# A change to a kernel

A Trainium2 kernel in raw Bass. Each change is traced through the code before it is run; then its result is given, and at the end why.

## The inputs

From the reference program:

~~~python
kernel_name = 'mk_adaln_d1_jaxref_r2_6effe8'
~~~

The reference program's inputs, by name, type and shape:

~~~text
L0_attn_x: float32 [4, 2048, 512]
L0_attn_W_qkv: float32 [512, 1536]
L0_attn_b_qkv: float32 [1536]
L0_attn_W_proj: float32 [512, 512]
L0_attn_b_proj: float32 [512]
L0_ffn_attn_mask: bool [2048, 2048]
L0_ffn_Wg: float32 [512, 16]
L0_ffn_Wq: float32 [16, 512, 64]
L0_ffn_bq: float32 [16, 64]
L0_ffn_Wkv: float32 [16, 512, 128]
L0_ffn_bkv: float32 [16, 128]
L0_ffn_Wo: float32 [16, 64, 512]
L0_ffn_bo: float32 [512]
L0_ffn_ln_g: float32 [512]
L0_ffn_ln_b: float32 [512]
L0_c: float32 [4, 512]
L0_wmod: float32 [512, 3072]
~~~

## The kernel

This version passes the check below. Parts that the changes do not touch are left out, as marked.

~~~python
from contextlib import ExitStack
import concourse.bass as bass
from concourse import mybir
ALU = mybir.AluOpType
ACT = mybir.ActivationFunctionType
AX = mybir.AxisListType
F32 = mybir.dt.float32
F16 = mybir.dt.float16
BF16 = mybir.dt.bfloat16
P = 128
EPS = 1e-5
W_SCALE = 64.0
M_SCALE = 256.0
MASKED = -1e30
def wait_value(count):
    return max(count, 0) if isinstance(count, int) else count
def adaln_block_kernel(nc, x, w_qkv, b_qkv, w_proj, b_proj, ln_g, ln_b, c, w_mod, b_cols, rope, out):
    B, T, C = x.shape
    N_QKV = w_qkv.shape[1]
    HS = 32
    H = C // HS
    HG = P // HS
    NG = H // HG
    KC = C // P
    NT = T // P
    QC = 512
    TPC = QC // P
    NC_ = T // QC
    GW = HG * 3 * HS
    R = 3 * HS
    RM = R + 2
    SCALE = float(HS) ** -0.5
    STEPS = [(cq, kt) for cq in range(NC_) for kt in range(TPC * (cq + 1))]
    UNITS = [(qt, kc) for qt in range(NT) for kc in range(qt // TPC + 1)]
    NS = len(STEPS)
    assert len(UNITS) == NS
    PAIRS = [s for s, (cq, kt) in enumerate(STEPS) if kt < TPC * cq and kt % 2 == 0]
    NP = len(PAIRS)
    LEAVE = {cq: max(i for i, (q, _) in enumerate(STEPS) if q == cq) + 1 for cq in range(NC_ - 1)}
    LEAVE[NC_ - 1] = -1
    FAST = {"leave": 0, 0: 1, 1: 1, 2: 2, 3: 2, "norm": 2, "high": 3, "low": 4, "store": 5}
    LATE = {0: 2, 1: 2, 2: 3, 3: 3, "norm": 3, "high": 4, "low": 4, "store": 5}
    SLOW = {"leave": 0, 0: 1, 1: 2, 2: 3, 3: 4, "norm": 4, "high": 5, "low": 6, "store": 7}
    def leaving(s, stage, own):
        for cq, at in LEAVE.items():
            steps = LATE if cq == NC_ - 1 else FAST if own else SLOW
            if stage in steps and at + steps[stage] == s:
                return cq
        return None
    T0 = (NT - NT // 3 - 1) // 2
    HEAD_AT = {6 + 2 * k: k for k in range(NT)}
    OWN_AT = {start + 2 * k: TPC * cq + k for cq, start in enumerate((12, 20, 31)) for k in range(TPC)}
    FIRST_TAIL = 2
    def tail_at(g, first, last):
        if first:
            return {}
        if g < 2:
            return {s: g * T0 + k for k, s in enumerate((2, 8, 16, 24, 30))}
        if g == (2 if last else 3):
            return {s: 2 * T0 + k for k, s in enumerate((2, 8, 14, 20, 26, 30))}
        return {}
    def head_at(g, last):
        return HEAD_AT if g == 2 and not last else {}
    def own_at(g, last):
        return OWN_AT if g == NG - 1 and last else {}
    def product_load(s, tail, head):
        def width(s):
            cq, kt = STEPS[s]
            return (TPC - max(kt - TPC * cq, 0)) / TPC
        load = 4 * width(s)
        if s > 0:
            load += 4.2 * width(s - 1)
            if STEPS[s - 1][1] >= TPC * STEPS[s - 1][0]:
                load += 4.2 * width(s - 1)
        return load + 4.2 * (s - 3 in PAIRS) + 6 * (s in tail) + 2 * (s in head)
    def vector_load(s, tail, head):
        load = 2.4 * sum(leaving(s, part, False) is not None for part in range(TPC))
        load += sum(c * (s - at in tail) for at, c in ((0, 1.7), (2, 2.2), (4, 4), (6, 2.2), (8, 4)))
        return load + 2.2 * (s + 2 in head)
    def unit_plan(tail, head):
        fits = lambda r: [min(5, max(0, r * product_load(s, tail, head) - vector_load(s, tail, head))) for s in range(NS)]
        r = 0.0
        while sum(fits(r)) < NS * HG:
            r += 0.01
        plan, k, done = [], 0, 0.0
        for room in fits(r):
            done += room
            upto = min(NS * HG, k + 5, int(done + 0.5))
            plan.append([(i // HG, i % HG) for i in range(k, upto)])
            k = upto
        assert k == NS * HG
        return plan
    ot_d = nc.dram_tensor("attn_out_T", (B, P, NG, 2, T), F16, kind="Internal").ap()
    mod_d = nc.dram_tensor("modulation", (B, 8, C), F32, kind="Internal").ap()
    w16_d = nc.dram_tensor("w_qkv_halves", (P, 2, KC, N_QKV), F16, kind="Internal").ap()
    with ExitStack() as ctx:
        def sb(name, shape, dt):
            return ctx.enter_context(nc.sbuf_tensor(name, shape, dt))
        def sem(name):
            return ctx.enter_context(nc.semaphore(name))
        hT = sb("hT", [P, 2, KC, T], F16)
        wg = sb("wg", [P, 2, KC, GW], F16)
        wp16 = sb("wp16", [P, 2, KC, C], F16)
        qk = sb("qk", [P, 2, 2, HG, T], F16)
        v32 = sb("v32", [P, 2, NT, HG * HS], F32)
        prob = sb("prob", [P, 3, 2, 2, QC], F32)
        psum2 = sb("psum2", [P, 2, 2, QC], F32)
        bc = sb("bc", [P, 6, C], F32)
        bv = sb("bv", [P, HG * HS], F32)
        bqk = sb("bqk", [P, NG * 2], F32)
        turn = sb("turn", [P, 2, 2, QC], F32)
        xs = sb("xs", [P, 2, C], F32)
        wk = sb("wk", [P, 2, C], F32)
        x1 = sb("x1", [P, 2, C], F32)
        otin = sb("otin", [P, 2, NG, 2, 2 * P], F16)
        xr = sb("xr", [P, 2, QC], F32)
        xw = sb("xw", [P, 2, QC], F32)
        half = sb("half", [P, 2, 2, QC], F16)
        osum = sb("osum", [P, QC], F32)
        dsum = sb("dsum", [P, QC], F32)
        ot16 = sb("ot16", [P, 2, QC], F16)
        mpart = sb("mpart", [P, HG, NT, NC_], F32)
        nmax = sb("nmax", [P, HG * NT], F32)
        nm16 = sb("nm16", [P, 2, HG * NT], F16)
        mrow = sb("mrow", [P, P], F16)
        ident = sb("ident", [P, P], F32)
        ident16 = sb("ident16", [P, P], F16)
        identb = sb("identb", [P, P], BF16)
        mask_qk = sb("mask_qk", [P, P], BF16)
# ... lines 130 to 133 left out
        colmod = sb("colmod", [P, 2, KC], F32)
        stats = sb("stats", [P, 2, 6], F32)
        mv = sb("mv", [P, 2, 2], F32)
        mv2 = sb("mv2", [P, 2, 2], F32)
        rstd = sb("rstd", [P, 2, 1], F32)
        rstd2 = sb("rstd2", [P, 2, 1], F32)
        vare = sb("vare", [P, 2, 1], F32)
        shift = sb("shift", [P, 2, 1], F32)
        neg_half = sb("neg_half", [P, 1], F32)
        neg_one = sb("neg_one", [P, 1], F32)
        eps_t = sb("eps_t", [P, 1], F32)
        stage_w = hT[:].rearrange("p a k t -> p (a k t)").bitcast(F32)
        stage_wqkv = stage_w[:, 0:KC * N_QKV].rearrange("p (k n) -> p k n", k=KC)
        stage_wproj = stage_w[:, KC * N_QKV:KC * (N_QKV + C)].rearrange("p (k n) -> p k n", k=KC)
        stage_wmod = qk[:].rearrange("p a b h t -> p (a b h t)").bitcast(F32)[:, 0:KC * 6 * C].rearrange(
            "p (k n) -> p k n", k=KC)
        stage_w16 = prob[:].rearrange("p a b h q -> p (a b h q)").bitcast(F16).rearrange(
            "p (a k n) -> p a k n", a=2, k=KC)
        rows = qk[:].rearrange("p a b h t -> p (a b h t)").bitcast(F32)[0:B, KC * 6 * C:(KC * 6 + 8) * C].rearrange(
            "p (m n) -> p m n", n=C)
        prow = v32[:].rearrange("p a t n -> p (a t n)")[0:B, 0:5 * C].rearrange("p (m n) -> p m n", n=C)
        end_x = psum2[:].rearrange("p a h q -> p (a h) q")
        end_wk, end_x1 = (prob[:].rearrange("p a b h q -> p (a b h) q")[:, TPC * i:TPC * (i + 1), :] for i in range(2))
        def tail_buffers(b, t):
            if isinstance(b, int) and b == B - 1 and t >= NT - TPC:
                i = t - (NT - TPC)
                return end_x[:, i, :], end_wk[:, i, :], end_x1[:, i, :]
            return xs[:, t % 2, :], wk[:, t % 2, :], x1[:, t % 2, :]
        NBK = 3
        ps_scores = [ctx.enter_context(nc.psum_tensor(f"ps_scores{i}", [P, QC], F32)) for i in range(NBK)]
        ps_out = ctx.enter_context(nc.psum_tensor("ps_out", [P, QC], F32))
        ps_den = ctx.enter_context(nc.psum_tensor("ps_den", [P, QC], F32))
        ring = [ctx.enter_context(nc.psum_tensor(f"ring{i}", [P, QC], F32)) for i in range(NBK)]
        mod_banks = ps_scores + [ps_out, ps_den, ring[2]]
        c_ld, w_ld, wm_ld, row_ld, rope_ld = (sem(n) for n in ("c_ld", "w_ld", "wm_ld", "row_ld", "rope_ld"))
        w_hi, wqkv_split, wproj_split, w_st = (sem(n) for n in ("w_hi", "wqkv_split", "wproj_split", "w_st"))
        consts, silu_e, silu_done, mod_mm, mod_row, mod_st, scale_rows = (
            sem(n) for n in ("consts", "silu_e", "silu_done", "mod_mm", "mod_row", "mod_st", "scale_rows"))
        turn_done, turn_free = sem("turn_done"), sem("turn_free")
        col_ld, bc_ld, ot_dma = (sem(n) for n in ("col_ld", "bc_ld", "ot_dma"))
        x_ld, ot_ld, out_dma = ([sem(f"{n}{i}") for i in range(2)] for n in ("x_ld", "ot_ld", "out_dma"))
        wg_ld = sem("wg_ld")
        head_stat, head_rstd, head_norm, head_scaled, head_hi, head_done = (
            sem(n) for n in ("head_stat", "head_rstd", "head_norm", "head_scaled", "head_hi", "head_done"))
        qk_mm, v_mm, x_evac, v_evac, turned, hi_done, lo_done = (
            sem(n) for n in ("qk_mm", "v_mm", "x_evac", "v_evac", "turned", "hi_done", "lo_done"))
        turn_ld = [sem(f"turn_ld{i}") for i in range(2)]
        stack_dma = [sem(f"stack_dma{i}") for i in range(2)]
        ring_full, ring_free = sem("ring_full"), sem("ring_free")
        max_split, max_turned, max_rows, max_dma = (
            sem(n) for n in ("max_split", "max_turned", "max_rows", "max_dma"))
        scores_done, exp_done, prob_used, pair_sum, pair_used = (
            sem(n) for n in ("scores_done", "exp_done", "prob_used", "pair_sum", "pair_used"))
        sums_left, recip_done, out_normed, out_hi, out_split, end_split = (
            sem(n) for n in ("sums_left", "recip_done", "out_normed", "out_hi", "out_split", "end_split"))
        tail_x_bias, tail_x1_sum, tail_stats1, tail_rstd1, tail_x1_shift, tail_stats2, tail_rstd2, tail_done = (
            sem(n) for n in ("tail_x_bias", "tail_x1_sum", "tail_stats1", "tail_rstd1", "tail_x1_shift",
                             "tail_stats2", "tail_rstd2", "tail_done"))
        def job_base(b):
            return NT // 2 if isinstance(b, int) and b == 0 else NT * b
        freed_by = ["dve"] * (NS * HG)
        for b in range(B):
            for g in range(NG):
                last = b == B - 1
                tail, head, own = tail_at(g, b == 0, last), head_at(g, last), own_at(g, last)
                plan = unit_plan(tail, head)
                for s in range(NS):
                    freed_by += ["dve"] * (0 if last and g == NG - 1 else len(plan[s]))
                    freed_by += ["dve"] * ((s in tail) + (s in own)) + ["act"] * (s in head)
        freed_by += ["dve"] * TPC
# ... lines 204 to 209 left out
        def job(G, c, kind):
            return 2 * (NC_ * G + c) + kind
        def batches(body):
            n = NS * HG
            for b in range(B):
                n = body(b, b == 0, b == B - 1, n)
            return n
        block = ctx.enter_context(nc.Block())
        @block.sync
        def _(sp):
            def load_x(b, t, to=None):
                if not isinstance(b, int):
                    sp.wait_ge(mod_st, 32)
                sp.dma_start(xs[:, t % 2, :] if to is None else to, x[b, t * P:(t + 1) * P, :]).then_inc(x_ld[t % 2], 16)
            def load_columns(b):
                with nc.allow_non_contiguous_dma(reason="a batch's columns of the modulation, 1024 words"):
                    for i in range(2):
                        sp.dma_start(colmod[:, i, :], mod_d[b, i, :].rearrange("(k p) -> p k", p=P)).then_inc(col_ld, 16)
            def load_group(g):
                sp.dma_start(wg[:].rearrange("p a k n -> p (a k) n"), w16_d[:, :, :, g * GW:(g + 1) * GW].rearrange(
                    "p a k n -> p (a k) n")).then_inc(wg_ld, 16)
                sp.dma_start(bv[:], b_qkv[g * GW + 2 * P:(g + 1) * GW].rearrange("(a n) -> a n", a=1).to_broadcast(
                    [P, P])).then_inc(wg_ld, 16)
# ... lines 233 to 247 left out
            sp.wait_ge(mod_st, 16)
            load_columns(0)
            for t in range(2, NT):
                sp.wait_ge(head_norm, t - 1)
                load_x(0, t)
                if t == 3:
                    sp.wait_ge(w_st, 16)
                    load_group(0)
                    sp.wait_ge(mod_row, 2)
                    sp.dma_start(mod_d[:, 2:8, :], rows[:, 2:8, :]).then_inc(mod_st, 16)
            sp.wait_ge(mod_st, 32)
            def load_turn(S):
                if S >= 2:
                    sp.wait_ge(turned, 2 * (S - 1))
                c = S % NC_
                sp.dma_start(turn[:, S % 2], rope[:, :, c * QC:(c + 1) * QC]).then_inc(turn_ld[S % 2], 16)
            def stack_halves(G, c, kind):
                j = job(G, c, kind)
                sp.wait_ge(lo_done, j + 1)
                for r, a in enumerate((0, 0, 1) if kind == 0 else (0, 1, 0)):
                    sp.dma_start(qk[r * HS:(r + 1) * HS, G % 2, kind, :, c * QC:(c + 1) * QC],
                                 half[:, kind, a, :]).then_inc(stack_dma[kind], 16)
            def qkv(G, before, row_load, tail_load):
                for c in range(NC_):
                    if c > 0:
                        stack_halves(G, c - 1, 1)
                    if G < NG * B - 1 or c < NC_ - 1:
                        load_turn(NC_ * G + c + 1)
                    if c == 0 and before is not None:
                        maxima_rows(before, before % 2)
                    if c == 0:
                        row_load()
                    stack_halves(G, c, 0)
                    if c == 2:
                        tail_load()
                stack_halves(G, NC_ - 1, 1)
            def maxima_rows(G, par):
                sp.wait_ge(max_rows, G + 1)
                for i in range(2):
                    sp.dma_start(qk[R + i:R + i + 1, par, 0, :, :].rearrange("p h (t q) -> p (h t) q", q=P),
                                 mrow[i * HG * NT:(i + 1) * HG * NT, :]).then_inc(max_dma, 16)
            def rows_load(b):
                sp.wait_ge(tail_done, wait_value(NT * b))
                sp.wait_ge(mod_st, 32)
                sp.dma_start(bc[:], mod_d[b, 2:8, :].rearrange("(a m) n -> a m n", a=1).to_broadcast(
                    [P, 6, C])).then_inc(bc_ld, 16)
            def tail_loads(b, t, xs_use, count):
                Z = NT * b + t
                if t % TPC == 0:
                    cq = t // TPC
                    sp.wait_ge(ot_dma, 16 * (NG * NC_ * (b + 1) - NC_ + cq + 1))
                if t % 2 == 0:
                    if t >= 4:
                        sp.wait_ge(tail_stats1, Z - 2)
                    sp.wait_ge(mod_st, 32)
                    sp.dma_start(otin[:, t // 2 % 2], ot_d[b, :, :, :, t * P:(t + 2) * P]).then_inc(ot_ld[t // 2 % 2], 16)
                sp.wait_ge(xs_use, count)
                load_x(b, t)
            def store_out(b, t):
                sp.wait_ge(tail_done, NT * b + t + 1)
                sp.wait_ge(mod_st, 32)
                sp.dma_start(out[b, t * P:(t + 1) * P, :], tail_buffers(b, t)[2]).then_inc(out_dma[t % 2], 16)
            def end_attention(t):
                sp.wait_ge(tail_stats1, NT * (B - 1) + t - 2)
                sp.dma_start(otin[:, t // 2 % 2, 0:NG - 1], ot_d[B - 1, :, 0:NG - 1, :, t * P:(t + 2) * P]).then_inc(
                    ot_ld[t // 2 % 2], 16)
            def body(b, first, last, n):
                for g in range(NG):
                    tail, head, own = tail_at(g, first, last), head_at(g, last), own_at(g, last)
                    def row_load():
                        if 0 in tail.values():
                            rows_load(b - 1)
                    def tail_load(at):
                        if at in tail:
                            t = tail[at]
                            Z = NT * (b - 1) + t
                            if t < 2 or (t < 2 * T0 + 2 and t >= 2 * T0 and not last):
                                tail_loads(b - 1, t, head_norm, NT * (b + 1 + (t > 1)))
                            else:
                                tail_loads(b - 1, t, tail_done, Z - 1)
                    if last and g == NG - 1:
                        maxima_rows(NG * b + g, g % 2)
                    else:
                        qkv(NG * b + g + 1, NG * b + g, row_load, lambda: tail_load(FIRST_TAIL))
                    if not (last and g >= NG - 2):
                        sp.wait_ge(v_evac, NC_ * (NG * b + g + 2))
                        load_group((g + 2) % NG)
                    for s in range(NS):
                        cq = leaving(s, "store", bool(own))
                        if cq == NC_ - 1 and g == 0 and not first:
# ... lines 338 to 348 left out
                        if s - 2 in own:
                            store_out(b, own[s - 2])
                        if own and s == NS - 2:
                            sp.wait_ge(pair_used, NP * (NG * B - 1))
                            sp.wait_ge(tail_x_bias, NT * B - TPC)
                            for t in range(NT - TPC, NT):
# ... lines 355 to 365 left out
            def store_ot(b, g, cq):
                sp.wait_ge(out_split, NC_ * (NG * b + g) + cq + 1)
                sp.wait_ge(mod_st, 32)
                sp.dma_start(ot_d[b, :, g, :, cq * QC:(cq + 1) * QC], ot16[:]).then_inc(ot_dma, 16)
            load_turn(0)
            qkv(0, None, lambda: None, lambda: None)
# ... lines 372 to 379 left out
        def _(pool):
# ... lines 381 to 398 left out
            def inv_std(dst, src):
                pool.tensor_tensor(vare[:, 0, :], src[:, 1:2], eps_t[:], ALU.add)
                pool.drain()
                return pool.tensor_tensor(dst, vare[:, 0, :], neg_half[:], ALU.pow)
            def head_tile(b, t):
                pool.wait_ge(head_stat, NT * b + t + 1)
                inverse = inv_std(rstd[:, t % 2, :], mv[:, t % 2, :])
                if b == 0:
                    inverse.then_inc(head_rstd, 1)
                else:
                    pool.tensor_tensor(shift[:, t % 2, :], mv[:, t % 2, 0:1], neg_one[:], ALU.mult)
                    pool.drain()
                    pool.tensor_tensor(shift[:, t % 2, :], shift[:, t % 2, :], rstd[:, t % 2, :], ALU.mult).then_inc(
                        head_rstd, 1)
            def head_low(b, t):
                pool.wait_ge(head_hi, NT * b + t + 1)
                pool.tensor_tensor(hT[:, 1, :, t * P:(t + 1) * P], x1[:, t % 2, :].rearrange("p (k q) -> p k q", k=KC),
                                   hT[:, 0, :, t * P:(t + 1) * P], ALU.subtract).then_inc(head_done, 1)
            def add_pair(G, j):
                s = PAIRS[j]
                for p in range(2):
                    pool.wait_ge(exp_done, HG * (NS * G + s + 1) + 2 * p + 2)
                    pool.wait_ge(pair_used, wait_value(NP * G + j))
                    pool.tensor_tensor(psum2[:, p, 0], prob[:, s % 3, p, 0], prob[:, (s + 1) % 3, p, 0], ALU.add)
                    pool.tensor_tensor(psum2[:, p, 1], prob[:, s % 3, p, 1], prob[:, (s + 1) % 3, p, 1],
                                       ALU.add).then_inc(pair_sum, 1)
            def out_norm(G, cq):
                pool.wait_ge(recip_done, TPC * (NC_ * G + cq + 1))
                pool.tensor_tensor(osum[:], osum[:], dsum[:], ALU.mult).then_inc(out_normed, 1)
            def out_low(G, cq):
                pool.wait_ge(out_hi, NC_ * G + cq + 1)
                pool.tensor_tensor(ot16[:, 1, :], osum[:], ot16[:, 0, :],
                                   ALU.subtract).then_inc(out_split, 1)
            def tail_x(b, t, job):
                if t == 0:
                    pool.wait_ge(bc_ld, 16 * (b + 1))
                x_, _, _ = tail_buffers(b, t)
                pool.wait_ge(x_ld[t % 2], 16 * (job + 1))
                pool.tensor_tensor(x_, x_, bc[:, 1, :], ALU.add).then_inc(tail_x_bias, 1)
            def tail_stage(b, t, stage, use, job):
                Z = NT * b + t
# ... lines 440 to 451 left out
            def tail_inverse1(b, t):
                pool.wait_ge(tail_stats1, NT * b + t + 1)
                inv_std(rstd[:, t % 2, :], mv[:, t % 2, :]).then_inc(tail_rstd1, 1)
                x_, _, x1_ = tail_buffers(b, t)
                pool.tensor_tensor(x_, x1_, bc[:, 5, :], ALU.add).then_inc(tail_x1_shift, 1)
            def tail_inverse2(b, t):
                pool.drain()
                pool.wait_ge(tail_stats2, NT * b + t + 1)
                inv_std(rstd2[:, t % 2, :], mv2[:, t % 2, :]).then_inc(tail_rstd2, 1)
# ... lines 461 to 470 left out
            def body(b, first, last, n):
                jobs = job_base(b)
                for g in range(NG):
                    G = NG * b + g
                    nxt = not (last and g == NG - 1)
                    pool.drain()
                    tail, head, own = tail_at(g, first, last), head_at(g, last), own_at(g, last)
                    plan = unit_plan(tail, head)
                    uses = {}
                    for s in range(NS):
                        if nxt:
                            n += len(plan[s])
                        if s in tail:
                            uses[tail[s]] = n
                        n += (s in tail) + (s in head) + (s in own)
                        if s - 1 in PAIRS and nxt:
                            add_pair(G, PAIRS.index(s - 1))
                        for stage in (0, 1, 3):
                            if s - 2 * stage in tail:
                                t = tail[s - 2 * stage]
                                job = jobs + t // 2 + (NT // 2 if t >= 2 * T0 and not last else 0)
                                tail_stage(b - 1, t, stage, uses[t], job)
                        if s in own:
# ... lines 494 to 504 left out
                        for stage, out_stage in (("norm", out_norm), ("low", out_low)):
                            cq = leaving(s, stage, bool(own))
                            if cq is not None and not (cq == NC_ - 1 and g == 0 and first):
                                out_stage(G - (cq == NC_ - 1), cq)
                return n
            batches(body)
            for t in range(NT - TPC, NT):
# ... lines 512 to 519 left out
        def _(act):
# ... lines 521 to 527 left out
            for t in range(NT):
# ... lines 529 to 531 left out
                for k in range(KC):
                    scaled = act.activation(x1[:, t % 2, k * P:(k + 1) * P], ring[t % NBK][:, k * P:(k + 1) * P],
                                            ACT.Identity, bias=colmod[:, 0, k:k + 1], scale=colmod[:, 1, k:k + 1])
                scaled.then_inc(turn_free, 1)
                act.drain()
                act.copy(hT[:, 0, :, t * P:(t + 1) * P],
                         x1[:, t % 2, :].rearrange("p (k q) -> p k q", k=KC)).then_inc(head_hi, 1)
            def leave_qk(G, g, c, kind):
                j = job(G, c, kind)
                act.wait_ge(qk_mm, j + 1)
                act.wait_ge(lo_done, wait_value(j - 1))
                bias = bqk[:, 2 * g + kind:2 * g + kind + 1]
                for lo in (0, P // 2):
                    hi = P // 2 - lo
                    act.activation(xw[lo:lo + P // 2, j % 2, :], ps_scores[kind][hi:hi + P // 2, :], ACT.Identity,
                                   bias=bias[hi:hi + P // 2, :], scale=1.0 / W_SCALE)
                act.activation(xr[:, j % 2, :], ps_scores[kind][:, :], ACT.Identity, bias=bias,
                               scale=1.0 / W_SCALE).then_inc(x_evac, 1)
            def high(G, c, kind):
                j = job(G, c, kind)
                act.wait_ge(turned, j + 1)
                act.wait_ge(stack_dma[kind], 48 * (NC_ * G + c))
                act.copy(half[:, kind, 0, :], xr[:, j % 2, :]).then_inc(hi_done, 1)
            def qkv(G, g, before):
                for c in range(NC_):
                    leave_qk(G, g, c, 0)
                    leave_qk(G, g, c, 1)
                    if c == 0 and before is not None:
                        maxima(before)
                    if c < NC_ - 1:
                        for kind in range(2):
                            high(G, c, kind)
            def maxima(G):
                act.wait_ge(max_turned, G + 1)
                act.wait_ge(max_dma, 32 * G)
                act.copy(mrow[:], ring[0][:, 0:P // 2].bitcast(F16)).then_inc(max_rows, 1)
            act.wait_ge(rope_ld, 16)
            qkv(0, 0, None)
            for kind in range(2):
                high(0, NC_ - 1, kind)
            def body(b, first, last, n):
                for g in range(NG):
                    G = NG * b + g
                    nxt = not (last and g == NG - 1)
                    if nxt:
                        qkv(G + 1, (g + 1) % NG, G)
                    else:
                        maxima(G)
                    tail, head, own = tail_at(g, b == 0, last), head_at(g, last), own_at(g, last)
                    plan = unit_plan(tail, head)
                    turns = {}
                    for s, (cq, kt) in enumerate(STEPS):
                        w = QC - P * max(kt - TPC * cq, 0)
                        S = NS * G + s
                        n += (len(plan[s]) if nxt else 0) + (s in tail) + (s in own)
                        if s in head:
                            turns[s] = n
                            n += 1
                        for h in range(HG):
                            p = h // 2
                            act.wait_ge(scores_done, HG * S + h + 1)
                            act.wait_ge(prob_used, wait_value(S - 2 if s >= 3 else NS * G))
                            if s < 3:
                                act.wait_ge(pair_sum, wait_value(2 * NP * G))
                            elif nxt and (s - 3 in PAIRS or s - 4 in PAIRS):
                                j = PAIRS.index(s - 3 if s - 3 in PAIRS else s - 4)
                                act.wait_ge(pair_sum, 2 * (NP * G + j) + p + 1)
                            act.activation(prob[:, s % 3, p, h % 2, 0:w], ps_scores[(HG * s + h) % NBK][:, 0:w], ACT.Exp,
                                           scale=SCALE).then_inc(exp_done, 1)
                            if s == 0 and h % 2 == 1 and nxt:
                                high(G + 1, NC_ - 1, h // 2)
                            if h == 0 and s - 1 in head:
                                head_evac(b + 1, head[s - 1], turns[s - 1])
                            if h == 2 and s + 1 in head:
                                head_normed(b + 1, head[s + 1])
                        if s - 1 in head:
                            head_high(b + 1, head[s - 1])
                        out = leaving(s, "leave", bool(own))
                        if out is not None:
                            leave(G, out)
                        out = leaving(s, "high", bool(own))
                        if out is not None and not (out == NC_ - 1 and g == 0 and first):
                            out_high(G - (out == NC_ - 1), out)
                    leave(G, NC_ - 1)
                return n
            def head_normed(b, t):
                act.wait_ge(head_rstd, NT * b + t + 1)
                if t == 0 and b > 1:
                    act.wait_ge(tail_done, NT * (b - 2) + 2 * T0)
                act.activation(wk[:, t % 2, :], xs[:, t % 2, :], ACT.Identity, bias=shift[:, t % 2, :],
                               scale=rstd[:, t % 2, :]).then_inc(head_norm, 1)
            def head_evac(b, t, use):
                if t == 0:
                    act.wait_ge(col_ld, 32 * (b + 1))
                    for i in range(2):
                        act.wait_ge(out_dma[i], wait_value(16 * (NT // 2 * (b - 2) + T0)))
                act.wait_ge(head_done, NT * b + t - 1)
                act.wait_ge(ring_full, use + 1)
                for k in range(KC):
                    scaled = act.activation(x1[:, t % 2, k * P:(k + 1) * P], ring[use % NBK][:, k * P:(k + 1) * P],
                                            ACT.Identity, bias=colmod[:, 0, k:k + 1], scale=colmod[:, 1, k:k + 1])
                scaled.then_inc(turn_free, 1)
                act.drain().then_inc(head_scaled, 1)
            def head_high(b, t):
                act.copy(hT[:, 0, :, t * P:(t + 1) * P],
                         x1[:, t % 2, :].rearrange("p (k q) -> p k q", k=KC)).then_inc(head_hi, 1)
            def leave(G, cq):
                last_step = NS * G + max(i for i, (q, _) in enumerate(STEPS) if q == cq)
                act.wait_ge(prob_used, last_step + 1)
                act.wait_ge(out_split, wait_value(NC_ * G + cq))
                act.copy(dsum[:], ps_den[:])
                act.copy(osum[:], ps_out[:]).then_inc(sums_left, 1)
            def out_high(G, cq):
                act.wait_ge(out_normed, NC_ * G + cq + 1)
                act.wait_ge(ot_dma, wait_value(16 * (NC_ * G + cq)))
                act.copy(ot16[:, 0, :], osum[:]).then_inc(out_hi, 1)
            batches(body)
        @block.vector
        def _(dve):
            def head_stats(b, t, job):
                dve.wait_ge(x_ld[t % 2], 16 * (job + 1))
                dve.wait_ge(head_rstd, wait_value(NT * b + t - 1))
                dve.bn_stats(stats[:, t % 2, :], xs[:, t % 2, :])
                dve.drain()
                dve.bn_aggr(mv[:, t % 2, :], stats[:, t % 2, :]).then_inc(head_stat, 1)
            def head_normed(b, t):
                dve.wait_ge(head_rstd, NT * b + t + 1)
                dve.tensor_scalar(wk[:, t % 2, :], xs[:, t % 2, :], mv[:, t % 2, 0:1], rstd[:, t % 2, :],
                                  ALU.subtract, ALU.mult).then_inc(head_norm, 1)
            dve.wait_ge(silu_e, 1)
            dve.tensor_scalar(eT[:], eT[:], 1.0, None, ALU.add)
# ... lines 663 to 667 left out
            for i, (st, dst, done) in enumerate(((stage_wqkv, stage_w16, wqkv_split), (stage_wproj, wp16, wproj_split))):
                dve.wait_ge(w_hi, i + 1)
                dve.scalar_tensor_tensor(dst[:, 1], st, W_SCALE, dst[:, 0], ALU.mult, ALU.subtract).then_inc(done, 1)
            for t in range(2):
                head_stats(0, t, 0)
                head_normed(0, t)
            dve.wait_ge(row_ld, 48)
            for j in range(6):
# ... lines 676 to 686 left out
                elif j == 4:
                    dve.tensor_scalar(rows[:, 4, :], src, 1.0, None, ALU.add)
                else:
                    dve.tensor_copy(gate, src)
                    dve.drain()
# ... lines 692 to 699 left out
                    if j == 2:
                        dve.tensor_scalar(rows[:, 2, :], gate, 1.0 / W_SCALE, None, ALU.mult)
                        dve.tensor_tensor(rows[:, 3, :], gate, prow[:, 0, :], ALU.mult)
                    else:
                        dve.tensor_tensor(rows[:, 6, :], gate, prow[:, 1, :], ALU.mult)
                        dve.tensor_tensor(rows[:, 7, :], gate, prow[:, 2, :], ALU.mult)
                    dve.drain()
            dve.drain().then_inc(mod_row, 1)
            dve.memset(mpart[:], -3e38)
            dve.drain()
            def turned_parts(G, c, kind):
                j = job(G, c, kind)
                S = NC_ * G + c
                dve.wait_ge(turn_ld[S % 2], 16 * (S // 2 + 1))
                dve.wait_ge(x_evac, j + 1)
                dve.tensor_tensor(xw[:, j % 2, :], xw[:, j % 2, :], turn[:, S % 2, 1, :], ALU.mult)
                dve.tensor_tensor(xr[:, j % 2, :], xr[:, j % 2, :], turn[:, S % 2, 0, :], ALU.mult)
                dve.drain()
            def turned_sum(G, c, kind):
                j = job(G, c, kind)
                dve.tensor_tensor(xr[:, j % 2, :], xr[:, j % 2, :], xw[:, j % 2, :], ALU.add).then_inc(turned, 1)
            def low(G, c, kind):
                j = job(G, c, kind)
                dve.wait_ge(hi_done, j + 1)
                dve.tensor_tensor(half[:, kind, 1, :], xr[:, j % 2, :], half[:, kind, 0, :], ALU.subtract).then_inc(lo_done, 1)
            def leave_v(G, c):
                dve.wait_ge(v_mm, NC_ * G + c + 1)
                bias = bv[:].rearrange("p (o n) -> p o n", o=1).to_broadcast([P, TPC, P])
                dve.scalar_tensor_tensor(v32[:, G % 2, TPC * c:TPC * (c + 1), :],
                                         ps_scores[2][:].rearrange("p (t n) -> p t n", t=TPC), 1.0 / W_SCALE, bias,
                                         ALU.mult, ALU.add).then_inc(v_evac, 1)
            def qkv(G):
                for c in range(NC_):
                    turned_parts(G, c, 0)
                    turned_sum(G, c, 0)
                    if c == NC_ - 1:
                        leave_v(G, c)
                    turned_parts(G, c, 1)
                    turned_sum(G, c, 1)
                    if c < NC_ - 1:
                        leave_v(G, c)
                        for kind in range(2):
                            low(G, c, kind)
            def unit_max(h, u, use):
                qt, kc = UNITS[u]
                w = min(QC, P * (qt + 1) - QC * kc)
                dve.wait_ge(ring_full, use + 1)
                dve.tensor_reduce(mpart[:, h, qt, kc:kc + 1], ring[use % NBK][:, 0:w], AX.X, ALU.max).then_inc(ring_free, 1)
            def maxima(G):
                dve.drain()
                dve.wait_ge(max_turned, wait_value(G))
                dve.tensor_reduce(nmax[:], mpart[:].rearrange("p h t k -> p (h t) k"), AX.X, ALU.max, negate=True)
                dve.drain()
                dve.tensor_scalar(nm16[:, 0, :], nmax[:], 1.0 / M_SCALE, None, ALU.mult)
                dve.drain()
                dve.scalar_tensor_tensor(nm16[:, 1, :], nmax[:], 1.0 / M_SCALE, nm16[:, 0, :], ALU.mult,
                                         ALU.subtract).then_inc(max_split, 1)
            def out_reciprocal(G, cq, part):
                dve.wait_ge(sums_left, NC_ * G + cq + 1)
                cols = slice(part * P, (part + 1) * P)
                dve.reciprocal(dsum[:, cols], dsum[:, cols]).then_inc(recip_done, 1)
            def out_parts(G, g, s, parts, first, own):
                for part in parts:
                    cq = leaving(s, part, own)
                    if cq is not None and not (cq == NC_ - 1 and g == 0 and first):
                        out_reciprocal(G - (cq == NC_ - 1), cq, part)
            def tail_product(b, t, use):
                dve.wait_ge(ring_full, use + 1)
                if t >= 2:
                    dve.wait_ge(tail_done, NT * b + t - 1)
                if t in (2 * T0, 2 * T0 + 1) and b < B - 2:
                    dve.wait_ge(head_scaled, NT * (b + 2))
                dve.tensor_tensor(wk[:, t % 2, :], ring[use % NBK][:, :], bc[:, 0, :], ALU.mult).then_inc(ring_free, 1)
            def tail_stage(b, t, stage):
                Z = NT * b + t
# ... lines 775 to 780 left out
                elif stage == 2:
                    dve.wait_ge(tail_rstd1, Z + 1)
                    dve.scalar_tensor_tensor(wk[:, i, :], x1[:, i, :], mv[:, i, 0:1], bc[:, 2, :], ALU.subtract, ALU.mult)
                elif stage == 3:
                    dve.drain()
                    dve.bn_stats(stats[:, i, :], wk[:, i, :])
                    dve.drain()
                    dve.bn_aggr(mv2[:, i, :], stats[:, i, :]).then_inc(tail_stats2, 1)
                else:
                    dve.wait_ge(tail_rstd2, Z + 1)
                    dve.scalar_tensor_tensor(wk[:, i, :], wk[:, i, :], mv2[:, i, 0:1], bc[:, 4, :], ALU.subtract, ALU.mult)
            def tail_second_row(b, t, stage):
                i = t % 2
                dve.drain()
                if stage == 2:
                    dve.scalar_tensor_tensor(wk[:, i, :], wk[:, i, :], rstd[:, i, :], bc[:, 3, :], ALU.mult, ALU.add)
                else:
                    dve.wait_ge(tail_x1_shift, NT * b + t + 1)
                    dve.scalar_tensor_tensor(x1[:, i, :], wk[:, i, :], rstd2[:, i, :], xs[:, i, :], ALU.mult,
                                             ALU.add).then_inc(tail_done, 1)
            def tail_first(b, t, use):
                x_, wk_, x1_ = tail_buffers(b, t)
                Z = NT * b + t
# ... lines 804 to 815 left out
            def tail_second(b, t):
                _, wk_, x1_ = tail_buffers(b, t)
                i = t % 2
                dve.wait_ge(tail_rstd1, NT * b + t + 1)
                dve.scalar_tensor_tensor(wk_, x1_, mv[:, i, 0:1], bc[:, 2, :], ALU.subtract, ALU.mult)
                dve.drain()
                dve.scalar_tensor_tensor(wk_, wk_, rstd[:, i, :], bc[:, 3, :], ALU.mult, ALU.add)
                dve.drain()
                dve.bn_stats(stats[:, i, :], wk_)
                dve.drain()
                dve.bn_aggr(mv2[:, i, :], stats[:, i, :]).then_inc(tail_stats2, 1)
            def tail_third(b, t):
                x_, wk_, x1_ = tail_buffers(b, t)
                i = t % 2
                dve.wait_ge(tail_rstd2, NT * b + t + 1)
                dve.wait_ge(tail_x1_shift, NT * b + t + 1)
                dve.scalar_tensor_tensor(wk_, wk_, mv2[:, i, 0:1], bc[:, 4, :], ALU.subtract, ALU.mult)
                dve.drain()
                dve.scalar_tensor_tensor(x1_, wk_, rstd2[:, i, :], x_, ALU.mult, ALU.add).then_inc(tail_done, 1)
# ... lines 835 to 845 left out
            def body(b, first, last, n):
                jobs = job_base(b)
                for g in range(NG):
                    G = NG * b + g
# ... lines 850 to 854 left out
                    for s in range(NS):
# ... lines 856 to 891 left out
                        n += s in head
                    if nxt:
                        maxima(G + 1)
                return n
            n = batches(body)
            dve.wait_ge(sums_left, NC_ * NG * B)
            dve.wait_ge(ot_dma, 16 * (NC_ * NG * B - 1))
            for part in range(TPC):
# ... lines 900 to 905 left out
                dve.drain()
                dve.tensor_tensor(ot16[:, 1, cols], osum[:, cols], ot16[:, 0, cols], ALU.subtract).then_inc(end_split, 1)
            for t in range(NT - TPC, NT + 2):
                if t < NT:
# ... lines 910 to 916 left out
        def _(pe):
# ... lines 918 to 925 left out
            def bank_free(use):
                if use >= NBK and freed_by[use - NBK] == "dve":
                    pe.wait_ge(ring_free, freed[use - NBK])
                elif use >= NBK:
                    pe.wait_ge(turn_free, NT + freed[use - NBK])
            def head_turn(b, t, use):
                pe.wait_ge(head_norm, NT * b + t + 1)
                bank_free(use)
                for k in range(KC):
                    mm = pe.transpose(ring[use % NBK][:, k * P:(k + 1) * P], wk[:, t % 2, k * P:(k + 1) * P], ident[:])
                mm.then_inc(ring_full, 1)
            def turn_maxima(G):
                pe.wait_ge(max_split, G + 1)
                pe.transpose(ring[0][:, 0:P // 2].bitcast(F16), nm16[:].rearrange("p a n -> p (a n)"),
                             ident16[:]).then_inc(max_turned, 1)
            def qkv(G, before):
                pe.wait_ge(wg_ld, 32 * (G + 1))
                for c in range(NC_):
                    for kind in range(2):
                        qk_job(G, c, kind)
                    if c == 0 and before is not None:
                        turn_maxima(before)
                    v_job(G, c)
            def qk_job(G, c, kind):
                if c > 0:
                    pe.wait_ge(x_evac, job(G, c - 1, kind) + 1)
                i = 0
                for a, w in ((0, 0), (0, 1), (1, 0)):
                    for k in range(KC):
                        mm = pe.matmul(ps_scores[kind][:, :], wg[:, w, k, kind * P:(kind + 1) * P],
                                       hT[:, a, k, c * QC:(c + 1) * QC], start=(i == 0), stop=(i == 3 * KC - 1))
                        i += 1
                mm.then_inc(qk_mm, 1)
            def v_job(G, c):
                if c > 0:
                    pe.wait_ge(v_evac, NC_ * G + c)
                for t in range(TPC * c, TPC * (c + 1)):
                    i = 0
                    for a, w in ((0, 0), (0, 1), (1, 0)):
                        for k in range(KC):
                            mm = pe.matmul(ps_scores[2][:, (t % TPC) * P:(t % TPC + 1) * P], hT[:, a, k, t * P:(t + 1) * P],
                                           wg[:, w, k, 2 * P:3 * P], start=(i == 0), stop=(i == 3 * KC - 1))
                            i += 1
                mm.then_inc(v_mm, 1)
            def unit_scores(G, h, u, use):
                qt, kc = UNITS[u]
                w = min(QC, P * (qt + 1) - QC * kc)
                diag = kc == qt // TPC
                if kc == 0 and h == 0 and qt % TPC == 0:
                    for kind in range(2):
                        pe.wait_ge(stack_dma[kind], 48 * (NC_ * G + qt // TPC + 1))
                bank_free(use)
                mm = pe.matmul(ring[use % NBK][:, 0:w], qk[0:R, G % 2, 0, h, qt * P:(qt + 1) * P],
                               qk[0:R, G % 2, 1, h, kc * QC:kc * QC + w], start=True, stop=not diag)
                if diag:
                    mm = pe.matmul(ring[use % NBK][:, w - P:w], identb[:], mask_qk[:], start=False, stop=True)
                mm.then_inc(ring_full, 1)
            def proj(b, t, use):
                if t == 0:
                    pe.wait_ge(wproj_split, 1)
                pe.wait_ge(ot_ld[t // 2 % 2], 16 * (NT // 4 * b + t // 4 + 1))
                bank_free(use)
                q = t % 2 * P
                i = 0
                for a, w in ((0, 0), (0, 1), (1, 0)):
                    for k in range(NG):
                        if k == NG - 1 and isinstance(b, int) and b == B - 1 and t >= NT - TPC:
                            pe.wait_ge(end_split, t - (NT - TPC) + 1)
                            qe = (t - (NT - TPC)) * P
                            att = ot16[:, a, qe:qe + P]
                        else:
                            att = otin[:, t // 2 % 2, k, a, q:q + P]
                        mm = pe.matmul(ring[use % NBK][:, :], att, wp16[:, w, k, :],
# ... lines 999 to 1001 left out
            def scores(G, par, s, h):
                cq, kt = STEPS[s]
                q0 = P * max(kt - TPC * cq, 0)
                w = QC - q0
                diag = kt >= TPC * cq
                k = HG * s + h
                pe.wait_ge(exp_done, wait_value(HG * NS * G + (k - NBK + 1 if k >= NBK else 0)))
                mm = pe.matmul(ps_scores[k % NBK][:, 0:w], qk[0:RM, par, 1, h, kt * P:(kt + 1) * P],
                               qk[0:RM, par, 0, h, cq * QC + q0:(cq + 1) * QC], start=True, stop=not diag)
                if diag:
                    mm = pe.matmul(ps_scores[k % NBK][:, 0:P], identb[:], mask_kq[:], start=False, stop=True)
                mm.then_inc(scores_done, 1)
            def values(G, par, s, paired):
                cq, kt = STEPS[s]
                q0 = P * max(kt - TPC * cq, 0)
                if kt == 0:
                    pe.wait_ge(sums_left, wait_value(NC_ * G + cq))
                pe.wait_ge(exp_done, HG * (NS * G + s + 1))
                for h in range(HG):
                    mm = pe.matmul(ps_out[h * HS:(h + 1) * HS, q0:QC], v32[:, par, kt, h * HS:(h + 1) * HS],
                                   prob[:, s % 3, h // 2, h % 2, 0:QC - q0], start=kt == 0,
                                   stop=kt == TPC * (cq + 1) - 1)
                if kt < TPC * cq and paired:
                    mm.then_inc(prob_used, 1)
            def denominators(G, s, paired):
                cq, kt = STEPS[s]
                if s - 2 in PAIRS and paired:
                    j = PAIRS.index(s - 2)
                    for h in range(HG):
                        if h % 2 == 0:
                            pe.wait_ge(pair_sum, 2 * (NP * G + j) + h // 2 + 1)
                        mm = pe.matmul(ps_den[h * HS:(h + 1) * HS, :], ones[:], psum2[:, h // 2, h % 2, :],
                                       start=kt == 2, stop=False)
                    mm.then_inc(pair_used, 1)
                if kt >= TPC * cq or not paired:
                    q0 = P * max(kt - TPC * cq, 0)
                    for h in range(HG):
                        mm = pe.matmul(ps_den[h * HS:(h + 1) * HS, q0:QC], ones[:],
                                       prob[:, s % 3, h // 2, h % 2, 0:QC - q0], start=kt == 0,
                                       stop=kt == TPC * (cq + 1) - 1)
                    mm.then_inc(prob_used, 1)
            for t in range(NT):
                pe.wait_ge(head_norm, t + 1)
# ... lines 1045 to 1050 left out
            qkv(0, None)
            for u in range(NS):
                for h in range(HG):
                    unit_scores(0, h, u, HG * u + h)
            def body(b, first, last, n):
                for g in range(NG):
                    G = NG * b + g
                    par = g % 2
                    nxt = not (last and g == NG - 1)
                    if nxt:
                        if g == NG - 1:
                            pe.wait_ge(head_done, NT * (b + 2))
                        qkv(G + 1, G)
                    else:
                        turn_maxima(G)
                    pe.wait_ge(max_rows, G + 1)
# ... lines 1067 to 1099 left out
_INS = ["L0_attn_x", "L0_attn_W_qkv", "L0_attn_b_qkv", "L0_attn_W_proj", "L0_attn_b_proj", "L0_ffn_ln_g",
        "L0_ffn_ln_b", "L0_c", "L0_wmod"]
def rope_tables(T, HS, HG):
    import numpy as np
    pos = np.arange(T, dtype=np.float32)[:, None]
    i = np.arange(1, HS // 2 + 1, dtype=np.float32)[None]
    theta = np.float32(1.0) / np.float32(10000.0) ** (np.float32(2.0) * (i - np.float32(1.0)) / np.float32(HS))
    ang = (pos * theta).T
    cos, sin = (np.repeat(f(ang), HG, axis=0) for f in (np.cos, np.sin))
    return np.stack([np.concatenate([cos, cos]), np.concatenate([-sin, sin])], axis=1).astype(np.float32)
def by_kind(a, NG, HG, HS):
    import numpy as np
    lead = a.shape[:-1]
    heads = a.reshape(lead + (NG, HG, 3, HS)).swapaxes(-3, -2)
    turned = heads[..., 0:2, :, :].reshape(lead + (NG, 2, HG, HS // 2, 2))
    turned = np.moveaxis(turned, (-3, -2, -1), (-1, -2, -3)).reshape(lead + (NG, 2, HG * HS))
    plain = heads[..., 2:3, :, :].reshape(lead + (NG, 1, HG * HS))
    return np.concatenate([turned, plain], axis=-2).reshape(a.shape)
def kernel(**inputs):
# ... lines 1119 to 1130 left out
    for name, value in named:
        a = _np.ascontiguousarray(value)
        arrays[f"in_{name}_dram"] = a
        args.append(nc.dram_tensor(f"in_{name}_dram", a.shape, _mybir.dt.from_np(a.dtype), kind="ExternalInput").ap())
    out = nc.dram_tensor("out_0_dram", inputs["L0_attn_x"].shape, _mybir.dt.float32, kind="ExternalOutput").ap()
# ... lines 1136 to 1139 left out
~~~

## The check

Each version is built for the chip and then run in the instruction-level simulator with its race detector on. The run must end, and the outputs must be finite and agree with the reference within bounds. A version can fail by a data race, a semaphore race, a deadlock, NaN or inf, wrong values, a read of memory that it has not written, or a refusal by the build. The simulator fills memory that was never written with NaN and refuses most reads of bytes that still belong to an earlier tile.

## Change 1, to the kernel above

~~~diff
--- before.py
+++ after.py
@@ -152,6 +152,10 @@
         rows = qk[:].rearrange("p a b h t -> p (a b h t)").bitcast(F32)[0:B, KC * 6 * C:(KC * 6 + 8) * C].rearrange(
             "p (m n) -> p m n", n=C)
         prow = v32[:].rearrange("p a t n -> p (a t n)")[0:B, 0:5 * C].rearrange("p (m n) -> p m n", n=C)
+        spare_half = prob[:, 2].rearrange("p b h q -> p (b h q)").bitcast(F16)[:, 0:4 * QC].rearrange(
+            "p (k a q) -> p k a q", k=2, a=2)
+        def halves(c):
+            return spare_half if c % 2 == 0 else half
         end_x = psum2[:].rearrange("p a h q -> p (a h) q")
         end_wk, end_x1 = (prob[:].rearrange("p a b h q -> p (a b h) q")[:, TPC * i:TPC * (i + 1), :] for i in range(2))
         def tail_buffers(b, t):
@@ -266,7 +270,7 @@
                 sp.wait_ge(lo_done, j + 1)
                 for r, a in enumerate((0, 0, 1) if kind == 0 else (0, 1, 0)):
                     sp.dma_start(qk[r * HS:(r + 1) * HS, G % 2, kind, :, c * QC:(c + 1) * QC],
-                                 half[:, kind, a, :]).then_inc(stack_dma[kind], 16)
+                                 halves(c)[:, kind, a, :]).then_inc(stack_dma[kind], 16)
             def qkv(G, before, row_load, tail_load):
                 for c in range(NC_):
                     if c > 0:
@@ -550,8 +554,11 @@
             def high(G, c, kind):
                 j = job(G, c, kind)
                 act.wait_ge(turned, j + 1)
-                act.wait_ge(stack_dma[kind], 48 * (NC_ * G + c))
-                act.copy(half[:, kind, 0, :], xr[:, j % 2, :]).then_inc(hi_done, 1)
+                act.wait_ge(stack_dma[kind], wait_value(48 * (NC_ * G + c - 1)))
+                if c == 0:
+                    act.wait_ge(prob_used, wait_value(NS * (G - 1)))
+                    act.wait_ge(pair_sum, wait_value(2 * NP * (G - 1)))
+                act.copy(halves(c)[:, kind, 0, :], xr[:, j % 2, :]).then_inc(hi_done, 1)
             def qkv(G, g, before):
                 for c in range(NC_):
                     leave_qk(G, g, c, 0)
@@ -591,6 +598,9 @@
                             p = h // 2
                             act.wait_ge(scores_done, HG * S + h + 1)
                             act.wait_ge(prob_used, wait_value(S - 2 if s >= 3 else NS * G))
+                            if s == 2 and h == 0 and nxt:
+                                for kind in range(2):
+                                    act.wait_ge(stack_dma[kind], 48 * (NC_ * (G + 1) + NC_ - 1))
                             if s < 3:
                                 act.wait_ge(pair_sum, wait_value(2 * NP * G))
                             elif nxt and (s - 3 in PAIRS or s - 4 in PAIRS):
@@ -721,7 +731,7 @@
             def low(G, c, kind):
                 j = job(G, c, kind)
                 dve.wait_ge(hi_done, j + 1)
-                dve.tensor_tensor(half[:, kind, 1, :], xr[:, j % 2, :], half[:, kind, 0, :], ALU.subtract).then_inc(lo_done, 1)
+                dve.tensor_tensor(halves(c)[:, kind, 1, :], xr[:, j % 2, :], halves(c)[:, kind, 0, :], ALU.subtract).then_inc(lo_done, 1)
             def leave_v(G, c):
                 dve.wait_ge(v_mm, NC_ * G + c + 1)
                 bias = bv[:].rearrange("p (o n) -> p o n", o=1).to_broadcast([P, TPC, P])
~~~

### Trace

1. The diff, hunk by hunk.
 - Hunk 1: new view `spare_half`, F16, over the first 4*QC halves of `prob[:, 2]`, and `halves(c)`, which gives the spare for even c and `half` for odd c.
 - Hunk 2: sync's `stack_halves` reads `halves(c)`; the increments on `stack_dma[kind]` stay.
 - Hunk 3: ScalarE's `high` waits for 48 less on `stack_dma[kind]`, adds waits on `prob_used` and `pair_sum` at c == 0, and writes `halves(c)`.
 - Hunk 4: a wait on `stack_dma` before the first Exp of step 2.
 - Hunk 5: VectorE's `low` reads and writes `halves(c)`.

2. Sizes. `OWN_AT` reaches s = 37. `mrow[i * HG * NT:(i + 1) * HG * NT]` for i = 0, 1 fills 128 rows, so HG = 4 gives NT = 16, NC_ = 4, TPC = 4, and NS = 4+8+12+16 = 40. `stage_w16` views 3*2*2*512 words, or 12288 halves, as 2*KC*3C, so C = 512, KC = 4 and NG = 4. `prob[:, 2]` holds 2048 words, or 4096 halves. The spare takes the first 2048 as (2, 2, 512), which is `prob[:, 2, 0, 0:2]`. The shapes match `half[:, kind, a, :]`, and no SBUF is added. F16 SBUF operands for ScalarE, VectorE and the DMA are the same kind as before.

3. Does the first write of the spare (G=0, c=0) hit the weights staged in `prob`? `high(0,0,·)` waits on `turned`, which follows `x_evac`, then `qk_mm`, then PE's `wg_ld` wait of 32. That load is issued after sync's `sp.wait_ge(w_st, 16)`. The staging store has drained by then, provided it is the one increment on `w_st` (its issue line is left out). Nothing printed points to a collision.

4. Is the spare free of the previous attention when `high(G, 0)` writes? `qkv(G)` precedes the steps of group G-1, so the last readers and writers of `prob[:, 2]` are in group G-2. One `prob_used` per step gives 40*(G-1) after group G-2, which is exactly the new wait. For G = 2 it is 40. Values and denominators matmuls complete in program order, so the last increment covers both. Pool's pair reads of slot 2 are covered by `2 * NP * (G - 1)`, two increments per pair. For G = 0 and 1 `wait_value` gives 0, which is right, as no attention has run. These waits cannot block: `leave(G-2, 3)` already waited for `last_step + 1` on the same engine.

5. The other side: the Exp of step 2 writes `prob[:, 2]`. With group G, the spare was last used by job c=2 of group G+1. Jobs of G+1 up to c=2 bring each `stack_dma[kind]` to 48*(4(G+1)+3), which is the value waited for. As a count it is right. At steps 0 and 1 slots 0 and 1 are written, which are disjoint from the spare. The c=3 job, run by ScalarE at s == 0, uses `half`, since 3 is odd. Whether the count proves completion is taken up in step 7.

6. Could the step 2 wait hang? Sync issues `stack_halves(G+1, 2, 1)` at its c = 3 trip. Before that come `tail_load(2)` and `maxima_rows`. With T0 = 5, the tails at s = 2 are t = 0, 5 and 10 (or similar), whose waits (`head_norm`, `tail_done` Z-1, `ot_dma` up to a chunk of an earlier group) belong to earlier groups. `max_rows` comes from ScalarE's own qkv. Before the change, `high(G+1, 3)` at s = 0 already waited for the same 48*(4(G+1)+3). The hang is ruled out by that earlier dependency.

7. What orders the DMAs counted by `stack_dma[kind]`? Take kind 0, G = 0.
 - Old code: `high(0,1)` waited 48, so job 0's three DMAs had all landed before `half` was rewritten, before `hi_done`, `lo_done` and hence before sync issued job 1's DMAs. Only one job per kind was ever in flight, and every threshold had one meaning.
 - New code: `high(0,0)` waits max(-48,0) = 0. `high(0,1)` waits 48*(0+1-1) = 0. So `half` is written, `low` raises `lo_done`, and sync issues job 1's three DMAs with job 0's three possibly unfinished.
 - `high(0,2)` waits 48*(2-1) = 48, then ScalarE overwrites `spare_half[:, 0, 0]`, which job 0's DMAs read. By now, on this semaphore's count alone, up to 96 increments can be outstanding: 48 from job 0 and 48 from job 1.
 Can 48 be met with job 0 unfinished? On this semaphore's count alone, for example, 40 from job 0 and 8 from job 1.

8. Look for another wait that closes it. In sync, between `stack_halves(G,0,0)` and `stack_halves(G,1,0)`, stand `stack_halves(G,0,1)` (waits `lo_done` only) and `load_turn` (waits `turned`, a VectorE increment); on `qkv(G+1)` also `maxima_rows` and row loads. None waits on `stack_dma`. VectorE's `low` waits `hi_done`. PE's `stack_dma` wait stands in `unit_scores`, which for G = 0 comes after all of `qkv(0, None)`. So nothing waits for job 0 before job 1 is issued.

9. Does issuing all of them from sync give the order? The Trainium skill's DMA page says completion is not FIFO per issuing engine. It also says that with two DMAs in flight on one semaphore, a wait for the earlier can pass on the later one's early engine increments. It asks for one semaphore per in-flight slot. `turn_ld`, `x_ld` and `out_dma` are split by parity in just that way; `stack_dma` is split by kind only, and now two slots per kind are in flight. By this semaphore alone, the 48-wait in `high(0,2)` is thus one that different increments can meet.

10. Same pattern elsewhere. `high(G,3)` waits 48*(4G+2) with job 4G+2 possibly in flight, so it needs the same check. The new step 2 wait, 48*(4(G+1)+3), can be filled by the c=3 job, issued after s = 0's `high`, so the Exp might write the spare while job c=2 still reads it. PE's `stack_dma` wait in `unit_scores`, 48*(NC_*G + qt // TPC + 1), has the same weakness with later chunks in flight.

11. At c == 0 of a later group the count is clean: units of that previous group waited for all four of its jobs in full before. So the fault starts anew in each qkv, first in group 0.

12. `low` and its neighbours: `lo_done` still orders the reads of `xr`, and `halves(c)` is named with the same c by writer, `low` and DMA. A value error from naming is not present. `leave_qk` still waits `lo_done` j-1 for the `xr` slot. Lines of body, kernel, proj, tail_first and tail_stage are partly left out.

13. Weighing. Buffer sizes, counts and the prob reuse hold. The fault is the ambiguous wait on `stack_dma[kind]` in `high(0, 2, ·)`, likely present on every build and early in the run. An overwrite of bytes still being read by job 0 would be its consequence and would come after the wait itself. The forecast is a semaphore race, with a data race report on the spare as the nearest alternative.

Verdict before the run: it fails with a semaphore race (chance of passing: 7 in 100).

### Result

The version failed with a semaphore race.

~~~text
SemaphoreRace: PE (I-25778) waits for semaphore $143 stack_dma0 >= 144, which can be met by SP (I-129) (incremented it to 112), SP (I-130) (incremented it to 128), SP (I-131) (incremented it to 144) and also by SP (I-139) (incremented it to 160), SP (I-140) (incremented it to 176), SP (I-141) (incremented it to 192): on hardware the wait may pass after either.
~~~

## Trying a fix

Trace step 10 found it: PE's wait for 144 on `stack_dma0` in `unit_scores` wants job c=2 of group 0 (SP I-129 to I-131, 112 to 144). Job c=3 (I-139 to I-141, 160 to 192) is issued after a wait for 96 only. Each parity needs its own count.

~~~diff
--- before.py
+++ after.py
@@ -183,5 +183,5 @@
             sem(n) for n in ("qk_mm", "v_mm", "x_evac", "v_evac", "turned", "hi_done", "lo_done"))
         turn_ld = [sem(f"turn_ld{i}") for i in range(2)]
-        stack_dma = [sem(f"stack_dma{i}") for i in range(2)]
+        stack_dma = [[sem(f"stack_dma{i}{j}") for j in range(2)] for i in range(2)]
         ring_full, ring_free = sem("ring_full"), sem("ring_free")
         max_split, max_turned, max_rows, max_dma = (
@@ -271,5 +271,5 @@
                 for r, a in enumerate((0, 0, 1) if kind == 0 else (0, 1, 0)):
                     sp.dma_start(qk[r * HS:(r + 1) * HS, G % 2, kind, :, c * QC:(c + 1) * QC],
-                                 halves(c)[:, kind, a, :]).then_inc(stack_dma[kind], 16)
+                                 halves(c)[:, kind, a, :]).then_inc(stack_dma[kind][c % 2], 16)
             def qkv(G, before, row_load, tail_load):
                 for c in range(NC_):
@@ -555,5 +555,5 @@
                 j = job(G, c, kind)
                 act.wait_ge(turned, j + 1)
-                act.wait_ge(stack_dma[kind], wait_value(48 * (NC_ * G + c - 1)))
+                act.wait_ge(stack_dma[kind][c % 2], 48 * (NC_ // 2 * G + c // 2))
                 if c == 0:
                     act.wait_ge(prob_used, wait_value(NS * (G - 1)))
@@ -601,5 +601,5 @@
                             if s == 2 and h == 0 and nxt:
                                 for kind in range(2):
-                                    act.wait_ge(stack_dma[kind], 48 * (NC_ * (G + 1) + NC_ - 1))
+                                    act.wait_ge(stack_dma[kind][0], 48 * (NC_ // 2) * (G + 2))
                             if s < 3:
                                 act.wait_ge(pair_sum, wait_value(2 * NP * G))
@@ -984,5 +984,5 @@
                 if kc == 0 and h == 0 and qt % TPC == 0:
                     for kind in range(2):
-                        pe.wait_ge(stack_dma[kind], 48 * (NC_ * G + qt // TPC + 1))
+                        pe.wait_ge(stack_dma[kind][qt // TPC % 2], 48 * (NC_ // 2 * G + qt // TPC // 2 + 1))
                 bank_free(use)
                 mm = pe.matmul(ring[use % NBK][:, 0:w], qk[0:R, G % 2, 0, h, qt * P:(qt + 1) * P],
~~~

Every job now follows a wait for all earlier jobs of its kind and parity, so no later increment can stand in for a counted one in `high`, the step 2 wait or `unit_scores`. With NC_ = 4 each group adds 96 per semaphore, which the new counts use. Two more semaphores are taken. The remaining risks are a left-out line that uses `stack_dma`, or a hidden race on the spare's slot of `prob`; the recount finds neither, so a pass is likely. Chance of passing: 88 in 100.

The patched version passed the check.

The run confirms that the five edited places pass together; none was tested alone, and the patched version was not run on a chip. By the code the patch cures the fault, since `high` puts each job's DMAs after the full count of the earlier jobs of its kind and parity. It keeps both buffers in flight and takes two more semaphores. Its counts with `NC_ // 2` and index `[0]` need an even NC_, which 4 is.

## Why change 1 failed

The rule is the Trainium skill's DMA page's: completion is not FIFO, so each slot in flight needs its own semaphore. An increment outside the counted ones is safe when it is ordered after the wait or after those that the wait counted.

Before the change, `high(0, 3, 0)` waited for 48*3 = 144, so chunk 2 had landed before `hi_done`, `lo_done` and chunk 3's issue.

On a chip the matmul could read chunk 2 columns of `qk` not yet landed; the page records stale data from this pattern. This kernel's chip behaviour is not run.

The trace in hindsight. Steps 7 to 9 found the pattern: two jobs per kind in flight on one semaphore, with no wait for the earlier one before the later is issued. Step 8 misplaces one thing: `maxima_rows` and `row_load` run at c == 0 before `stack_halves(G, 0, 0)`, not between it and `stack_halves(G, 1, 0)`. Its conclusion is unaffected, as neither waits on `stack_dma`. Step 10 named the PE wait that the message reports.

Step 13 names the wrong wait where it says "The fault is the ambiguous wait on `stack_dma[kind]` in `high(0, 2, ·)`". The one reported is PE's. Why ScalarE's was not the one reported is not shown.

The result confirms the doubt about PE's wait. It does not show the step 2 Exp overwrite of step 10; in the patched version that Exp waits on parity 0 for 96*(G+2), which only chunks 0 and 2 fill.

Step 3 rested on the left-out issue line of the `w_st` store.

To carry over. When a second buffer lets another group of DMAs be issued before the previous one is waited for, recheck every wait on their shared completion semaphore, on every engine, including lines that the change leaves alone. Give each slot in flight its own semaphore, unless every increment that a wait does not count is ordered after that wait or after the increments that it counts.
